# A change to a kernel

A Trainium2 kernel in Tile for eight cores. Each change is traced through the code before it is run; then its result is given, and at the end why.

## The inputs

From the reference program:

~~~python
kernel_name = 'mk_sandwich_d1_jaxref_r8_cc53a6'
~~~

The reference program's inputs, by name, type and shape, before any split over the cores:

~~~text
L0_attn_x: bfloat16 [1, 1024, 256]
L0_attn_w_norm: bfloat16 [256]
L0_attn_W_in: bfloat16 [1552, 256]
L0_attn_w_conv: bfloat16 [512, 1, 4]
L0_attn_dt_bias: bfloat16 [16]
L0_attn_A_log: bfloat16 [16]
L0_attn_W_h2i: bfloat16 [512, 16]
L0_attn_W_out: bfloat16 [256, 512]
L0_ffn_gate_w: bfloat16 [64, 256]
L0_ffn_e_bias: bfloat16 [64]
L0_ffn_w1: bfloat16 [64, 128, 256]
L0_ffn_w2: bfloat16 [64, 256, 128]
L0_ffn_shared_up_w: bfloat16 [512, 256]
L0_ffn_shared_down_w: bfloat16 [256, 512]
~~~

## The kernel

This version passes the check below.

~~~python
import concourse.bass as bass
from concourse import mybir
AF = mybir.ActivationFunctionType
ALU = mybir.AluOpType
ET = mybir.EngineType
BF = mybir.dt.bfloat16
F32 = mybir.dt.float32
F32R = mybir.dt.float32r
F16 = mybir.dt.float16
G8 = [list(range(8))]
CORES = ("core_a", "core_b", "hbm")
E1 = 1e-5
E2 = 1.1920929e-07
def input_shard_spec():
    return {
        "L0_attn_x": (None, CORES, None),
        "L0_ffn_w1": (CORES, None, None),
        "L0_ffn_w2": (CORES, None, None),
    }
def kernel(tc, ins, outs):
    nc = tc.nc
    V, S, P, T = nc.vector, nc.scalar, nc.gpsimd, nc.tensor
    a = {k.replace("L0_attn_", "").replace("L0_ffn_", ""): v for k, v in ins.items()}
    out = outs[0]
    with tc.sbuf_pool(name="sb", bufs=1) as sb, tc.psum_pool(name="pp", bufs=1) as pp, tc.tile_pool(name="dr", bufs=1, space=bass.MemoryType.DRAM) as dr, \
            tc.manual_schedule(engines={ET.Activation, ET.DVE, ET.PE, ET.SP, ET.Pool}):
        def t(name, shape, dt=F32):
            return sb.tile(shape, dt, name=name, tag=name)
        def bank(tag, shape, dt=F32):
            bank.n += 1
            return pp.tile(shape, dt, name=f"p{bank.n}", tag=tag)
        bank.n = 0
        tpn = [0]
        def tpbank(shape=(128, 8, 128)):
            tpn[0] ^= 1
            return bank(f"tp{tpn[0]}", list(shape), BF)
        def evS(d, s):
            S.copy(d, s)
        def evV(d, s):
            V.tensor_copy(d, s)
        def gather(dst, src, shared=None, **kw):
            with tc.collective(replica_groups=G8, shared_outs=[(shared if shared is not None else dst)], sems=1) as cc:
                (recv,) = cc.sems
                inc = cc.remote_dma_broadcast_einops(dst, src, remote_sem=recv, **kw)
                cc.wait_inc(recv, inc, acquire=[(shared if shared is not None else dst)])
        AG = dict(repeat="R p f -> S p R f")
        A2A = dict(rearrange="R p S f -> S p R f")
        xt = t("xt", [128, 256], BF)
        nc.sync.dma_start(out=xt[:], in_=a["x"][0, :, :])
        wdt = t("wdt", [16, 256], BF)
        S.dma_start(out=wdt[:], in_=a["W_in"][1024:1040, :])
        wnb = t("wnb", [128, 2], BF)
        S.dma_start(out=wnb[:], in_=a["w_norm"][:].rearrange("(k p) -> p k", p=128))
        S.preload_act_table_set("natural_log_exp_and_others")
        dcol = t("dcol", [16, 2], BF)
        S.dma_start(out=dcol[:, 0:1], in_=a["dt_bias"][:].unsqueeze(1))
        wxi = t("wxi", [128, 4, 256], BF)
        nc.sync.dma_start(out=wxi[:], in_=a["W_in"][512:1024, :].rearrange("(k p) d -> p k d", p=128))
        wbc = t("wbc", [128, 4, 256], BF)
        nc.sync.dma_start(out=wbc[:], in_=a["W_in"][1040:1552, :].rearrange("(k p) d -> p k d", p=128))
        wz = t("wz", [128, 4, 256], BF)
        nc.sync.dma_start(out=wz[:], in_=a["W_in"][0:512, :].rearrange("(k p) d -> p k d", p=128))
        wh = t("wh", [128, 4, 16], BF)
        nc.sync.dma_start(out=wh[:], in_=a["W_h2i"].rearrange("(k p) h -> p k h", p=128))
        wo = t("wo", [128, 2, 512], BF)
        nc.sync.dma_start(out=wo[:], in_=a["W_out"].rearrange("(k p) i -> p k i", p=128))
        pid = V.partition_id()
        identb = t("identb", [128, 128], BF)
        P.memset(identb[:], 1.0)
        P.affine_select(identb[:], identb[:], pattern=[[-1, 128]], compare_op=ALU.is_equal, fill=0.0, base=0, channel_multiplier=1)
        identf = t("identf", [128, 128])
        P.memset(identf[:], 1.0)
        cb = t("cb", [128, 3])
        P.memset(cb[:, 0:1], E1)
        P.memset(cb[:, 1:2], E1 * E2)
        P.memset(cb[:, 2:3], 1.0)
        hr = t("hr", [128, 9, 6], F16)
        P.memset(hr[:], 0.0)
        P.affine_select(identf[:], identf[:], pattern=[[-1, 128]], compare_op=ALU.is_equal, fill=0.0, base=0, channel_multiplier=1)
        wcb = t("wcb", [128, 4, 4], BF)
        P.dma_start(out=wcb[:], in_=a["w_conv"].rearrange("(k p) o t -> p k (o t)", p=128))
        rep = t("rep", [16, 2, 8, 16], BF)
        P.memset(rep[:], 1.0)
        P.affine_select(rep[:], rep[:], pattern=[[-8, 2], [-1, 8], [0, 16]], compare_op=ALU.is_equal, fill=0.0, base=0, channel_multiplier=1)
        dg = t("dg", [128, 4, 4, 128], BF)
        def diag(m0, m1):
            v = dg[:, m0:m1].rearrange("p m j f -> p (m j) f")
            P.affine_select(v, wcb[:, m0:m1, :].rearrange("p m j -> p (m j)").unsqueeze(2).broadcast_to([128, 4 * (m1 - m0), 128]),
                            pattern=[[0, 4 * (m1 - m0)], [-1, 128]], compare_op=ALU.is_equal, fill=0.0, base=0, channel_multiplier=1)
        def stats(src, nm):
            st = t("st" + nm, [128, 6])
            mv = t("mv" + nm, [128, 2])
            V.bn_stats(st[:], src)
            V.bn_aggr(mv[:], st[:])
            return mv
        def rsq(mv, nm, scale=1.0, bias=None):
            l = t("ln" + nm, [128, 1])
            r = t("rs" + nm, [128, 1])
            S.activation(l[:], mv[:, 1:2], AF.Ln, bias=cb[:, 0:1] if bias is None else bias, scale=scale)
            S.activation(r[:], l[:], AF.Exp, scale=-0.5)
            return r
        mv0 = stats(xt[:], "0")
        s0 = rsq(mv0, "0", scale=1.0 + E2, bias=cb[:, 1:2])
        r1 = rsq(mv0, "r1")
        S.dma_start(out=dcol[:, 1:2], in_=a["A_log"][:].unsqueeze(1))
        def transposes(chunks, ps=None):
            ps = tpbank() if ps is None else ps
            for i, c in enumerate(chunks):
                T.transpose(ps[:, i, :], c, identb[:])
            return ps
        def transpose_set(dst, chunks, evac):
            ps = transposes(chunks)
            evac(dst, ps[:])
        def warm(n, w=4):
            tpn[0] ^= 1
            ps = bank(f"tp{tpn[0]}", [128, w, 128])
            for i in range(n):
                T.matmul(ps[:], lhsT=identb[:], rhs=identb[:].unsqueeze(1).broadcast_to([128, w, 128]), start=True, stop=True)
        warm(4)
        psd = tpbank((128, 2, 16))
        for k in range(2):
            T.transpose(psd[:, k, :], wdt[:, k * 128:(k + 1) * 128], identb[0:16, 0:16])
        wdtT = t("wdtT", [128, 2, 16, 16], BF)
        V.tensor_copy(wdtT[:], psd[:].unsqueeze(3).broadcast_to([128, 2, 16, 16]))
        warm(2)
        xs = t("xs", [128, 256])
        V.tensor_scalar(xs[:], xt[:], mv0[:, 0:1], s0[:], op0=ALU.subtract, op1=ALU.mult)
        wn = t("wn", [128, 2])
        V.tensor_copy(wn[:], wnb[:])
        wxiT = t("wxiT", [128, 2, 4, 128], BF)
        pwx = tpbank()
        for c in range(4):
            T.transpose(pwx[:, c, :], wxi[:, c, 0:128], identb[:])
        pxT = [bank("b5", [128, 128]), bank("b1", [128, 128])]
        xnT = t("xnT", [128, 2, 131], F16)
        xnL = t("xnL", [128, 2, 128], F16)
        for k in range(2):
            T.transpose(pxT[k][:], xs[:, k * 128:(k + 1) * 128], identf[:])
        for c in range(4):
            T.transpose(pwx[:, 4 + c, :], wxi[:, c, 128:256], identb[:])
        S.activation(xnT[:, 0, 3:131], pxT[0][:], AF.Copy, scale=wn[:, 0:1])
        V.tensor_scalar(xnT[:, 1, 3:131], pxT[1][:], wn[:, 1:2], None, op0=ALU.mult)
        hs = t("hs", [128, 2, 3], F16)
        V.tensor_copy(hs[:], xnT[:, :, 128:131])
        gather(hr[:, 1:9, :], hs[:].rearrange("p a b -> p (a b)"), shared=hr[:], **AG)
        su = t("su", [128, 4, 256], BF)
        w1 = t("w1", [128, 8, 256], BF)
        w2 = t("w2", [128, 8, 2, 128], BF)
        sd = t("sd", [128, 2, 512], BF)
        for w in (w1, su, sd):
            P.memset(w[0:1, 0, 0:2], 0.0)
        P.memset(w2[0:1, 0, 0, 0:2], 0.0)
        V.tensor_copy(wxiT[:].rearrange("p k c f -> p (k c) f"), pwx[:])
        for k in (1, 0):
            V.scalar_tensor_tensor(xnL[:, k, :], pxT[k][:], wn[:, k:k + 1], xnT[:, k, 3:131], op0=ALU.mult, op1=ALU.subtract)
        diag(0, 2)
        diag(2, 4)
        hp = t("hp", [128, 2, 9])
        P.memset(hp[:], 0.0)
        zer = t("zer", [128, 128])
        P.memset(zer[:], 0.0)
        gw = t("gw", [64, 256], BF)
        nc.sync.dma_start(out=gw[:], in_=a["gate_w"][:, :])
        eb = t("eb", [128, 64], BF)
        nc.sync.dma_start(out=eb[:], in_=a["e_bias"][:].unsqueeze(0).broadcast_to([128, 64]))
        nc.sync.dma_start(out=w1[:], in_=a["w1"].rearrange("e i d -> i e d"))
        nc.sync.dma_start(out=su[:], in_=a["shared_up_w"].rearrange("(k p) d -> p k d", p=128))
        nc.sync.dma_start(out=sd[:], in_=a["shared_down_w"].rearrange("(k p) i -> p k i", p=128))
        nc.sync.dma_start(out=w2[:], in_=a["w2"].rearrange("e (p k) i -> p e k i", k=2))
        pdt = bank("b0", [128, 2, 128])
        for m in range(2):
            T.matmul(pdt[:, m, :], lhsT=rep[:, m].rearrange("p h n -> p (h n)"), rhs=dcol[:, 0:1].broadcast_to([16, 128]), start=True, stop=False)
            for k in range(2):
                T.matmul(pdt[:, m, :], lhsT=wdtT[:, k, m * 8:(m + 1) * 8, :].rearrange("p h n -> p (h n)"), rhs=xnT[:, k, 3:131], start=False, stop=(k == 1))
        pxi = [bank("b3", [128, 2, 131]), bank("b4", [128, 2, 131])]
        for m in range(4):
            for k in range(2):
                T.matmul(pxi[m // 2][:, m % 2, 3:131], lhsT=wxiT[:, k, m, :], rhs=xnT[:, k, 3:131], start=(k == 0), stop=(k == 1))
        ab = t("ab", [128, 2, 128])
        ee = t("ee", [128, 2, 128])
        ll = t("ll", [128, 2, 128])
        sp = t("sp", [128, 2, 128])
        eA = t("eA", [128, 2])
        nA = t("nA", [128, 2])
        for k in range(2):
            S.activation(ab[:, k, :], pdt[:, k, :], AF.Abs)
        for k in range(2):
            S.activation(ee[:, k, :], ab[:, k, :], AF.Exp, scale=-1.0)
        for k in range(2):
            S.activation(ll[:, k, :], ee[:, k, :], AF.Ln, bias=cb[:, 2:3])
        warm(3, 2)
        pA = bank("b2", [128, 2])
        for k in range(2):
            T.matmul(pA[:, k:k + 1], lhsT=rep[:, k].rearrange("p h n -> p (h n)"), rhs=dcol[:, 1:2], start=True, stop=True)
        V.tensor_copy(xnT[:, :, 0:3], hr[:, bass.ds(pid, 1), :].rearrange("p o (a b) -> p (o a) b", b=3))
        for m in range(4):
            for k in range(2):
                T.matmul(pxi[m // 2][:, m % 2, 0:3], lhsT=wxiT[:, k, m, :], rhs=xnT[:, k, 0:3], start=(k == 0), stop=(k == 1))
        xib = t("xib", [128, 4, 131], F16)
        S.activation(eA[:], pA[:], AF.Exp)
        V.scalar_tensor_tensor(sp[:, 0, :], pdt[:, 0, :], 0.0, ll[:, 0, :], op0=ALU.max, op1=ALU.add)
        V.tensor_scalar(nA[:], eA[:], -1.0, None, op0=ALU.mult)
        V.scalar_tensor_tensor(sp[:, 1, :], pdt[:, 1, :], 0.0, ll[:, 1, :], op0=ALU.max, op1=ALU.add)
        V.tensor_copy(xib[:, 0:2, :], pxi[0][:])
        V.tensor_copy(xib[:, 2:4, :], pxi[1][:])
        wbcT = t("wbcT", [128, 2, 4, 128], BF)
        transpose_set(wbcT[:].rearrange("p k c f -> p (k c) f"),
                      [wbc[:, c, k * 128:(k + 1) * 128] for k in range(2) for c in range(4)], evV)
        HP = t("HP", [128, 4, 128])
        dA = t("dA", [128, 2, 128])
        for k in range(2):
            S.activation(dA[:, k, :], sp[:, k, :], AF.Exp, scale=nA[:, k:k + 1])
        S.preload_act_table_set("silu_and_others")
        def proj(dst, wT):
            i = 0
            for l in range(2):
                for k in range(2):
                    T.matmul(dst, lhsT=wT(k), rhs=(xnL[:, k, :] if l else xnT[:, k, 3:131]), start=(i == 0), stop=(i == 3))
                    i += 1
        mm = t("mm", [128, 2, 128], BF)
        P.memset(mm[:], 1.0 / 32)
        for j in range(2):
            v = mm[:, j, :].rearrange("p (h n) -> p h n", n=16)
            P.affine_select(v, v, pattern=[[-32, 8], [0, 16]], compare_op=ALU.is_ge, fill=0.0, base=128 * j, channel_multiplier=1)
            P.affine_select(v, v, pattern=[[32, 8], [0, 16]], compare_op=ALU.is_ge, fill=0.0, base=31 - 128 * j, channel_multiplier=-1)
        whx = t("whx", [128, 4, 16, 16], BF)
        P.tensor_copy(whx[:], wh[:].unsqueeze(3).broadcast_to([128, 4, 16, 16]))
        warm(2, 2)
        pcv = [bank("b5", [128, 2, 128]), bank("b1", [128, 2, 128])]
        for m in range(4):
            for j in range(4):
                T.matmul(pcv[m // 2][:, m % 2, :], lhsT=dg[:, m, j, :], rhs=xib[:, m, j:j + 128], start=(j == 0), stop=(j == 3))
        sx = t("sx", [128, 4, 128], F16)
        for k in range(2):
            S.activation(sx[:, 2 * k:2 * k + 2, :], pcv[k][:], AF.Silu)
        pB = bank("b2", [128, 2, 128])
        for m in range(2):
            proj(pB[:, m, :], lambda k: wbcT[:, k, m, :])
        tB = t("tB", [128, 2, 128])
        for k in range(2):
            V.tensor_tensor_scan(HP[:, k, :], dA[:, k, :], zer[:], 1.0, op0=ALU.mult, op1=ALU.add)
        V.tensor_tensor(tB[:], sp[:], pB[:], op=ALU.mult)
        wzT = t("wzT", [128, 2, 4, 128], BF)
        pwz = transposes([wz[:, c, k * 128:(k + 1) * 128] for k in range(2) for c in range(4)])
        S.copy(wzT[:].rearrange("p k c f -> p (k c) f"), pwz[:])
        pxm = [bank("b4", [128, 128]), bank("b0", [128, 128])]
        u = t("u", [128, 2, 128])
        for k in range(2):
            for j in range(2):
                T.matmul(pxm[k][:], lhsT=mm[:, j, :], rhs=sx[:, 2 * k + j, :], start=(j == 0), stop=(j == 1))
            V.tensor_tensor(u[:, k, :], tB[:, k, :], pxm[k][:], op=ALU.mult)
        for k in range(2):
            V.tensor_tensor_scan(HP[:, 2 + k, :], dA[:, k, :], u[:, k, :], 0.0, op0=ALU.mult, op1=ALU.add)
        pl = t("pl", [128, 4])
        V.tensor_copy(pl[:], HP[:, :, 127])
        R = t("R", [128, 8, 4])
        gather(R[:], pl[:], **AG)
        ones = t("ones", [128, 128], BF)
        P.memset(ones[:], 1.0)
        tri = t("tri", [128, 128], BF)
        P.affine_select(tri[:], ones[:], pattern=[[1, 128]], compare_op=ALU.is_gt, fill=0.0, base=0, channel_multiplier=-1)
        iot = t("iot", [128, 4, 64, 2], BF)
        P.iota(iot[:], pattern=[[0, 4], [1, 64], [0, 2]], base=-64, channel_multiplier=0, allow_small_or_imprecise_dtypes=True)
        hz = t("hz", [128, 4, 258], BF)
        P.memset(hz[:], 0.0)
        whT = t("whT", [128, 2, 4, 128], F32R)
        transpose_set(whT[:].rearrange("p k c f -> p (k c) f"),
                      [whx[:, c, 8 * k:8 * k + 8, :].rearrange("p h n -> p (h n)") for k in range(2) for c in range(4)], evS)
        pC = bank("b5", [128, 2, 128])
        for m in range(2):
            proj(pC[:, m, :], lambda k: wbcT[:, k, 2 + m, :])
        gst = t("gst", [64, 6])
        V.bn_stats(gst[:], gw[:])
        gmv = t("gmv", [64, 2])
        V.bn_aggr(gmv[:], gst[:])
        xl = t("xl", [128, 256])
        V.tensor_scalar(xl[:], xt[:], mv0[:, 0:1], r1[:], op0=ALU.subtract, op1=ALU.mult)
        hc0 = t("hc0", [128, 2, 128])
        V.tensor_tensor(hc0[:], HP[:, 2:4, :], pC[:], op=ALU.mult)
        CC = t("CC", [128, 2, 128])
        V.tensor_tensor(CC[:], HP[:, 0:2, :], pC[:], op=ALU.mult)
        woT = t("woT", [128, 4, 2, 128], F32R)
        transpose_set(woT[:].rearrange("p c k f -> p (c k) f"),
                      [wo[:, k, c * 128:(c + 1) * 128] for c in range(4) for k in range(2)], evS)
        pz = bank("b3", [128, 4, 128])
        for m in range(4):
            proj(pz[:, m, :], lambda k: wzT[:, k, m, :])
        sz = t("sz", [128, 4, 128])
        S.activation(sz[:], pz[:], AF.Silu)
        S.preload_act_table_set("natural_log_exp_and_others")
        gcf = t("gcf", [64, 256])
        P.tensor_scalar(gcf[:], gw[:], gmv[:, 0:1], -1.0, op0=ALU.subtract, op1=ALU.mult)
        po = bank("b4", [128, 256])
        T.matmul(po[:], lhsT=identf[:], rhs=xl[:], start=True, stop=False)
        for k in range(2):
            V.tensor_tensor_scan(hp[:, k, 1:9], R[:, :, k], R[:, :, 2 + k], 0.0, op0=ALU.mult, op1=ALU.add)
        hin = t("hin", [128, 2])
        V.tensor_copy(hin[:], hp[:, :, bass.ds(pid, 1)].rearrange("p k o -> p (k o)"))
        hc = t("hc", [128, 2, 128], F32R)
        for k in range(2):
            V.scalar_tensor_tensor(hc[:, k, :], CC[:, k, :], hin[:, k:k + 1], hc0[:, k, :], op0=ALU.mult, op1=ALU.add)
        ebm = t("ebm", [128, 1])
        V.tensor_reduce(ebm[:], eb[:], axis=mybir.AxisListType.X, op=ALU.min)
        ebp = t("ebp", [128, 64])
        V.tensor_scalar(ebp[:], eb[:], ebm[:], 2.0 ** -10, op0=ALU.subtract, op1=ALU.add)
        pyi = [bank("b1", [128, 2, 128]), bank("b0", [128, 2, 128])]
        yg = t("yg", [128, 4, 128], F32R)
        for m in range(4):
            for k in range(2):
                T.matmul(pyi[m // 2][:, m % 2, :], lhsT=whT[:, k, m, :], rhs=hc[:, k, :], start=(k == 0), stop=(k == 1))
        w1T = t("w1T", [128, 2, 8, 128], BF)
        transpose_set(w1T[:, 0, :, :], [w1[:, e, 0:128] for e in range(8)], evS)
        for i in range(2):
            V.tensor_tensor(yg[:, 2 * i:2 * i + 2, :], pyi[i][:], sz[:, 2 * i:2 * i + 2, :], op=ALU.mult)
        for m in range(4):
            T.matmul(po[:], lhsT=yg[:, m, :], rhs=woT[:, m, :, :].rearrange("p k f -> p (k f)"), start=False, stop=(m == 3))
        pm2 = t("pm2", [128, 2])
        V.tensor_reduce(pm2[:], identf[:].rearrange("p (s e) -> p e s", e=2), axis=mybir.AxisListType.X, op=ALU.add)
        mv1 = stats(po[:], "1")
        q1 = rsq(mv1, "1")
        transpose_set(w1T[:, 1, :, :], [w1[:, e, 128:256] for e in range(8)], evS)
        x2p = t("x2p", [128, 256])
        V.scalar_tensor_tensor(x2p[:], po[:], q1[:], xt[:], op0=ALU.mult, op1=ALU.add)
        psg = bank("b2", [128, 2, 64])
        for k in range(2):
            T.transpose(psg[:, k, :], gcf[:, k * 128:(k + 1) * 128], identf[0:64, 0:64])
        gT = t("gT", [128, 2, 64], F32R)
        S.copy(gT[:], psg[:])
        warm(1)
        px2 = bank("b1", [128, 2, 128])
        for k in range(2):
            T.transpose(px2[:, k, :], x2p[:, k * 128:(k + 1) * 128], identf[:])
        mv2 = stats(x2p[:], "2")
        x2T = t("x2T", [128, 2, 128], F32R)
        V.tensor_copy(x2T[:], px2[:])
        q2 = rsq(mv2, "2")
        plg = bank("b3", [128, 64])
        for k in range(2):
            T.matmul(plg[:], lhsT=x2T[:, k, :], rhs=gT[:, k, :], start=(k == 0), stop=(k == 1))
        xn2b = t("xn2b", [128, 256], BF)
        V.tensor_scalar(xn2b[:], x2p[:], mv2[:, 0:1], q2[:], op0=ALU.subtract, op1=ALU.mult)
        xr = t("xr", [128, 8, 256], BF)
        gather(xr[:], xn2b[:], **AG)
        warm(2)
        en = t("en", [128, 64])
        S.activation(en[:], plg[:], AF.Exp, scale=q2[:])
        sco = t("sco", [128, 64])
        S.activation(sco[:], en[:], AF.Ln, bias=cb[:, 2:3])
        S.activation(sco[:], sco[:], AF.Exp, scale=-1.0)
        sc = t("sc", [128, 8, 8])
        V.tensor_tensor(sc[:].rearrange("p g e -> p (g e)"), sco[:], ebp[:], op=ALU.add)
        g8 = t("g8", [128, 8, 8])
        for g in range(8):
            V.max(g8[:, g, :], sc[:, g, :])
        gs = t("gs", [128, 8])
        V.tensor_tensor(gs[:], g8[:, :, 0], g8[:, :, 1], op=ALU.add)
        gtop = t("gtop", [128, 8])
        V.max(gtop[:], gs[:])
        mk = t("mk", [128, 8, 8])
        V.scalar_tensor_tensor(mk[:], gs[:].unsqueeze(2).broadcast_to([128, 8, 8]), gtop[:, 3:4], sc[:], op0=ALU.is_ge, op1=ALU.mult)
        etop = t("etop", [128, 8])
        mkf = mk[:].rearrange("p g e -> p (g e)")
        V.max(etop[:], mkf)
        Mv = t("Mv", [128, 8, 8], BF)
        V.tensor_scalar(Mv[:], mk[:], etop[:, 5:6], None, op0=ALU.is_ge)
        M = t("M", [128, 8, 8], BF)
        gather(M[:], Mv[:], **A2A)
        wsel = t("wsel", [128, 64])
        wsum = t("wsum", [128, 1])
        V.scalar_tensor_tensor(wsel[:], mkf, etop[:, 5:6], sco[:], op0=ALU.is_ge, op1=ALU.mult, accum_out=wsum[:])
        wden = t("wden", [128, 1])
        V.tensor_scalar(wden[:], wsum[:], 1e-20, 0.4, op0=ALU.add, op1=ALU.mult)
        wr = t("wr", [128, 1])
        V.reciprocal(wr[:], wden[:])
        gv = t("gv", [128, 8, 8], BF)
        V.tensor_scalar(gv[:].rearrange("p g e -> p (g e)"), wsel[:], wr[:], None, op0=ALU.mult)
        gr = t("gr", [128, 8, 8], BF)
        gather(gr[:], gv[:], **A2A)
        suT = t("suT", [128, 2, 4, 128], BF)
        transpose_set(suT[:].rearrange("p k c f -> p (k c) f"),
                      [su[:, c, k * 128:(k + 1) * 128] for k in range(2) for c in range(4)], evS)
        sdT = t("sdT", [128, 4, 2, 128], BF)
        transpose_set(sdT[:].rearrange("p c k f -> p (c k) f"),
                      [sd[:, k, c * 128:(c + 1) * 128] for c in range(4) for k in range(2)], evS)
        psl = bank("b5", [128, 2], BF)
        T.transpose(psl[:, 0:1], iot[0:1, 0, :, :].rearrange("p s e -> p (s e)"), identb[0:1, 0:1])
        scol = t("scol", [128, 1])
        S.copy(scol[:], psl[:, 0:1])
        psx = bank("b1", [128, 2, 128], BF)
        for k in range(2):
            T.transpose(psx[:, k, :], xn2b[:, k * 128:(k + 1) * 128], identb[:])
        xhT = t("xhT", [128, 2, 128], BF)
        S.copy(xhT[:], psx[:])
        w2T = t("w2T", [128, 8, 256], BF)
        for hf in range(2):
            transpose_set(w2T[:, 4 * hf:4 * hf + 4, :].rearrange("p e (f k) -> p e k f", k=2),
                          [w2[:, e, k, :] for e in range(4 * hf, 4 * hf + 4) for k in range(2)],
                          lambda d, p_: S.copy(d, p_.rearrange("p (e k) f -> p e k f", k=2)))
        phs = bank("b2", [128, 4, 128])
        for m in range(4):
            for k in range(2):
                T.matmul(phs[:, m, :], lhsT=suT[:, k, m, :], rhs=xhT[:, k, :], start=(k == 0), stop=(k == 1))
        ppos = bank("b1", [128, 8, 8])
        T.matmul(ppos[:], lhsT=tri[:], rhs=M[:], start=True, stop=False)
        for i in range(7):
            T.matmul(ppos[:, i + 1:8, :], lhsT=ones[:], rhs=M[:, i:i + 1, :].broadcast_to([128, 7 - i, 8]), start=False, stop=(i == 6))
        pmv = t("pmv", [128, 8, 8], BF)
        V.scalar_tensor_tensor(pmv[:], M[:], -64.0, ppos[:], op0=ALU.mult, op1=ALU.add)
        pT = tpbank((64, 128))
        T.transpose(pT[:], pmv[:].rearrange("p j e -> p (j e)"), identb[:])
        pmT = t("pmT", [64, 128], BF)
        S.copy(pmT[:], pT[:])
        pmD = dr.tile([8, 8, 128], BF, name="pmD", tag="pmD")
        nc.sync.dma_start(out=pmD[:].rearrange("e j t -> j e t"), in_=pmT[:])
        B = t("B", [128, 4, 1024], BF)
        OHT = t("OHT", [128, 4, 1024], BF)
        def bload(eng, e, t0, t1):
            eng.dma_start(out=B[e:128:2, :, t0:t1],
                          in_=pmD[:].rearrange("(c e) j t -> e c (j t)", e=2)[e, :, t0:t1].unsqueeze(0).broadcast_to([64, 4, t1 - t0]))
        bload(nc.sync, 0, 0, 256)
        bload(nc.sync, 0, 256, 512)
        bload(nc.sync, 0, 512, 1024)
        bload(nc.sync, 1, 512, 1024)
        hsr = t("hsr", [128, 4, 128], BF)
        S.activation(hsr[:], phs[:], AF.Relu)
        hsq = t("hsq", [128, 4, 128], BF)
        S.activation(hsq[:], hsr[:], AF.Square)
        OH = [[t(f"OH{h}{j}", [128, 2, 64, 2], BF) for j in range(8)] for h in range(2)]
        pxd = [[bank("b3", [128, 256]), bank("b4", [128, 256])], [bank("b5", [128, 256]), bank("b0", [128, 256])]]
        xd = [t(f"xd{h}", [128, 2, 2, 64, 2], BF) for h in range(2)]
        def oh(h, j):
            V.tensor_tensor(OH[h][j][:], iot[:, 2 * h:2 * h + 2], pmv[:, j, 4 * h:4 * h + 4].rearrange("p (c e) -> p c e", e=2).unsqueeze(2).broadcast_to([128, 2, 64, 2]), op=ALU.is_equal)
        def gat(h, j):
            for k in range(2):
                T.matmul(pxd[h][k][:], lhsT=xr[:, j, k * 128:(k + 1) * 128], rhs=OH[h][j][:].rearrange("p c s e -> p (c s e)"), start=(j == 0), stop=(j == 7))
        def xdv(h, k):
            return xd[h][:, k].rearrange("p c s e -> p (c s e)")
        def iseq(q):
            V.tensor_scalar(OHT[:, :, 256 * q:256 * q + 256], B[:, :, 256 * q:256 * q + 256], scol[:], None, op0=ALU.is_equal)
        pup0 = bank("b2", [128, 4, 64])
        pup = [pup0[:, 0:2], pup0[:, 2:4], bank("b3", [128, 2, 64])[:], bank("tp0", [128, 2, 64])[:]]
        def up(h):
            for e in range(4):
                for k in range(2):
                    T.matmul(pup[2 * h + e // 2][:, e % 2, :], lhsT=w1T[:, k, 4 * h + e, :], rhs=xd[h][:, k, e // 2, :, e % 2], start=(k == 0), stop=(k == 1))
        hr1 = t("hr1", [128, 8, 64], BF)
        hr1v = hr1[:].rearrange("p (c e) s -> p c e s", e=2)
        hzv = hz[:].rearrange("p c (e x) -> p c e x", e=2)[:, :, :, 0:128].rearrange("p c e (s t) -> p c e s t", t=2)[:, :, :, :, 0]
        pg = bank("b1", [128, 4, 2])
        def pgs(c):
            h, cc_ = c // 2, c % 2
            for j in range(8):
                T.matmul(pg[:, c, :], lhsT=OH[h][j][:].rearrange("p c s e -> p c (s e)")[:, cc_, :], rhs=gr[:, j, 2 * c:2 * c + 2], start=(j == 0), stop=(j == 7))
        pyd = [bank(b, [128, 256]) for b in ("b4", "b2", "b5", "b0")]
        def down(c):
            for e in range(2):
                T.matmul(pyd[c][:], lhsT=hz[:, c, 128 * e:128 * e + 128], rhs=w2T[:, 2 * c + e, :], start=(e == 0), stop=(e == 1))
        yd = t("yd", [128, 4, 256], BF)
        gsm = t("gsm", [128, 4, 2])
        gsl = t("gsl", [128, 4])
        for j in range(8):
            oh(0, j)
            gat(0, j)
        for k in range(2):
            S.copy(xdv(0, k), pxd[0][k][:])
        bload(P, 1, 0, 256)
        bload(P, 1, 256, 512)
        for j in range(8):
            oh(1, j)
            gat(1, j)
            if j == 3:
                up(0)
        S.activation(hr1[:, 0:4, :], pup0[:], AF.Relu)
        V.tensor_tensor(hzv[:, 0:2], hr1v[:, 0:2], hr1v[:, 0:2], op=ALU.mult)
        S.copy(xdv(1, 0), pxd[1][0][:])
        V.tensor_copy(xdv(1, 1), pxd[1][1][:])
        iseq(0)
        for c in range(3):
            pgs(c)
        up(1)
        pgs(3)
        for c in (2, 3):
            S.activation(hr1[:, 2 * c:2 * c + 2, :], pup[c], AF.Relu)
        V.tensor_tensor(gsm[:], pg[:], pm2[:].unsqueeze(1).broadcast_to([128, 4, 2]), op=ALU.mult)
        V.tensor_tensor(gsl[:], gsm[:, :, 0], gsm[:, :, 1], op=ALU.add)
        for c in (2, 3):
            V.tensor_tensor(hzv[:, c], hr1v[:, c], hr1v[:, c], op=ALU.mult)
        DS = (0, 128, 208, 256)
        NP = 3
        dw = [DS[h + 1] - DS[h] for h in range(NP)]
        part = [t(f"part{h}", [128, 8, dw[h]], BF) for h in range(NP)]
        rr = [t(f"rr{h}", [128, 8, dw[h]], BF) for h in range(NP)]
        def sct(dst, h, j, c):
            T.matmul(dst, lhsT=OHT[:, c, 128 * j:128 * j + 128], rhs=yd[:, c, DS[h]:DS[h + 1]], start=(c == 0), stop=(c == 3))
        for c in range(4):
            down(c)
        for c in (0, 1, 3):
            S.activation(yd[:, c, :], pyd[c][:], AF.Copy, scale=gsl[:, c:c + 1])
        iseq(1)
        V.tensor_scalar(yd[:, 2, :], pyd[2][:], gsl[:, 2:3], None, op0=ALU.mult)
        pe = [bank(b, [128, dw[0]]) for b in ("b1", "b3", "tp1", "tp0")]
        for c0 in (0, 2):
            for j in range(4):
                for c in (c0, c0 + 1):
                    sct(pe[j][:], 0, j, c)
        iseq(2)
        iseq(3)
        for j in range(4):
            (evV if j % 2 else evS)(part[0][:, j, :], pe[j][:])
        tags = iter(("b4", "b2", "b5", "b0", "b1", "b3", "tp0", "tp1", "b4"))
        for h, groups in enumerate((((4, 6), (6, 7), (7, 8)), ((0, 4), (4, 7), (7, 8)), ((0, 4), (4, 7), (7, 8)))):
            for g, (j0, j1) in enumerate(groups):
                po2 = bank(next(tags), [128, j1 - j0, dw[h]])
                for j in range(j0, j1):
                    for c in range(4):
                        sct(po2[:, j - j0, :], h, j, c)
                (evV if g % 2 else evS)(part[h][:, j0:j1, :], po2[:])
        with tc.collective(replica_groups=G8, shared_outs=[r[:] for r in rr], sems=NP) as cc:
            rs = cc.sems
            incs = [cc.remote_dma_broadcast_einops(rr[h][:], part[h][:], remote_sem=rs[h], **A2A) for h in range(NP)]
            for h in range(NP):
                cc.wait_inc(rs[h], incs[h], acquire=[rr[h][:]])
        mr = t("mr", [128, 1])
        V.tensor_tensor(mr[:], mv1[:, 0:1], q1[:], op=ALU.mult)
        x2 = t("x2", [128, 256])
        V.tensor_scalar(x2[:], x2p[:], mr[:], None, op0=ALU.subtract)
        st3 = t("st3", [128, NP, 6])
        pacc = [bank(b, [128, w]) for b, w in zip(("b2", "b5", "b0"), dw)]
        sdf = sdT[:].rearrange("p c k f -> p c (k f)")
        for h in range(NP):
            for m in range(4):
                T.matmul(pacc[h][:], lhsT=hsq[:, m, :], rhs=sdf[:, m, DS[h]:DS[h + 1]], start=(m == 0), stop=False)
        for h in range(NP):
            for j in range(8):
                T.matmul(pacc[h][:], lhsT=identb[:], rhs=rr[h][:, j, :], start=False, stop=(j == 7))
            V.bn_stats(st3[:, h, :], pacc[h][:])
        mv3 = t("mv3", [128, 2])
        V.bn_aggr(mv3[:], st3[:].rearrange("p h s -> p (h s)"))
        q3 = rsq(mv3, "3")
        fl = t("fl", [128, 256])
        fo = t("fo", [128, 256], BF)
        for h in range(NP):
            V.tensor_scalar(fl[:, DS[h]:DS[h + 1]], pacc[h][:], mv3[:, 0:1], None, op0=ALU.subtract)
        V.scalar_tensor_tensor(fo[:], fl[:], q3[:], x2[:], op0=ALU.mult, op1=ALU.add)
        fin = t("fin", [128, 8, 256], BF)
        FS = (0, 32, 72, 108, 128)
        fv = [fin[FS[i]:FS[i + 1]] for i in range(4)]
        with tc.collective(replica_groups=G8, shared_outs=fv, sems=4) as cc:
            fs = cc.sems
            inc = [cc.remote_dma_broadcast_einops(fv[i], fo[FS[i]:FS[i + 1], :], remote_sem=fs[i], **AG) for i in range(4)]
            for i in range(4):
                cc.wait_inc(fs[i], inc[i], acquire=[fv[i]])
        ov = out[0].rearrange("(r p) f -> p r f", p=128)
        for i in range(4):
            (S if i % 2 else nc.sync).dma_start(out=ov[FS[i]:FS[i + 1]], in_=fv[i])
~~~

## The check

Each version is built for the chip and then run in the instruction-level simulator with its race detector on. The run must end, and the outputs must be finite and agree with the reference within bounds. A version can fail by a data race, a semaphore race, a deadlock, NaN or inf, wrong values, a read of memory that it has not written, or a refusal by the build. The simulator fills memory that was never written with NaN and refuses most reads of bytes that still belong to an earlier tile. Tile gives a tile its slot at its first write; tiles of one tag take their slots in the order in which the code first writes them, while other ready work may be reordered; a deadlock over slots is found when the kernel is built.

## Change 1, to the kernel above

~~~diff
--- before.py
+++ after.py
@@ -446,11 +446,11 @@
         hr1 = t("hr1", [128, 8, 64], BF)
         hr1v = hr1[:].rearrange("p (c e) s -> p c e s", e=2)
         hzv = hz[:].rearrange("p c (e x) -> p c e x", e=2)[:, :, :, 0:128].rearrange("p c e (s t) -> p c e s t", t=2)[:, :, :, :, 0]
-        pg = bank("b1", [128, 4, 2])
+        pg = [bank("b1", [128, 2, 2]), bank("tp1", [128, 2, 2])]
         def pgs(c):
             h, cc_ = c // 2, c % 2
             for j in range(8):
-                T.matmul(pg[:, c, :], lhsT=OH[h][j][:].rearrange("p c s e -> p c (s e)")[:, cc_, :], rhs=gr[:, j, 2 * c:2 * c + 2], start=(j == 0), stop=(j == 7))
+                T.matmul(pg[h][:, cc_, :], lhsT=OH[h][j][:].rearrange("p c s e -> p c (s e)")[:, cc_, :], rhs=gr[:, j, 2 * c:2 * c + 2], start=(j == 0), stop=(j == 7))
         pyd = [bank(b, [128, 256]) for b in ("b4", "b2", "b5", "b0")]
         def down(c):
             for e in range(2):
@@ -458,6 +458,9 @@
         yd = t("yd", [128, 4, 256], BF)
         gsm = t("gsm", [128, 4, 2])
         gsl = t("gsl", [128, 4])
+        def gsum(h):
+            V.tensor_tensor(gsm[:, 2 * h:2 * h + 2], pg[h][:], pm2[:].unsqueeze(1).broadcast_to([128, 2, 2]), op=ALU.mult)
+            V.tensor_tensor(gsl[:, 2 * h:2 * h + 2], gsm[:, 2 * h:2 * h + 2, 0], gsm[:, 2 * h:2 * h + 2, 1], op=ALU.add)
         for j in range(8):
             oh(0, j)
             gat(0, j)
@@ -474,6 +477,7 @@
         V.tensor_tensor(hzv[:, 0:2], hr1v[:, 0:2], hr1v[:, 0:2], op=ALU.mult)
         S.copy(xdv(1, 0), pxd[1][0][:])
         V.tensor_copy(xdv(1, 1), pxd[1][1][:])
+        gsum(0)
         iseq(0)
         for c in range(3):
             pgs(c)
@@ -481,10 +485,9 @@
         pgs(3)
         for c in (2, 3):
             S.activation(hr1[:, 2 * c:2 * c + 2, :], pup[c], AF.Relu)
-        V.tensor_tensor(gsm[:], pg[:], pm2[:].unsqueeze(1).broadcast_to([128, 4, 2]), op=ALU.mult)
-        V.tensor_tensor(gsl[:], gsm[:, :, 0], gsm[:, :, 1], op=ALU.add)
         for c in (2, 3):
             V.tensor_tensor(hzv[:, c], hr1v[:, c], hr1v[:, c], op=ALU.mult)
+        gsum(1)
         DS = (0, 128, 208, 256)
         NP = 3
         dw = [DS[h + 1] - DS[h] for h in range(NP)]
@@ -498,7 +501,7 @@
             S.activation(yd[:, c, :], pyd[c][:], AF.Copy, scale=gsl[:, c:c + 1])
         iseq(1)
         V.tensor_scalar(yd[:, 2, :], pyd[2][:], gsl[:, 2:3], None, op0=ALU.mult)
-        pe = [bank(b, [128, dw[0]]) for b in ("b1", "b3", "tp1", "tp0")]
+        pe = [bank(b, [128, dw[0]]) for b in ("b1", "b3", "tp0", "tp1")]
         for c0 in (0, 2):
             for j in range(4):
                 for c in (c0, c0 + 1):
@@ -541,9 +544,10 @@
         fo = t("fo", [128, 256], BF)
         for h in range(NP):
             V.tensor_scalar(fl[:, DS[h]:DS[h + 1]], pacc[h][:], mv3[:, 0:1], None, op0=ALU.subtract)
-        V.scalar_tensor_tensor(fo[:], fl[:], q3[:], x2[:], op0=ALU.mult, op1=ALU.add)
+        for d0, d1 in ((0, DS[2]), (DS[2], 256)):
+            V.scalar_tensor_tensor(fo[:, d0:d1], fl[:, d0:d1], q3[:], x2[:, d0:d1], op0=ALU.mult, op1=ALU.add)
         fin = t("fin", [128, 8, 256], BF)
-        FS = (0, 32, 72, 108, 128)
+        FS = (0, 40, 64, 104, 128)
         fv = [fin[FS[i]:FS[i + 1]] for i in range(4)]
         with tc.collective(replica_groups=G8, shared_outs=fv, sems=4) as cc:
             fs = cc.sems
~~~

### Trace

1. The diff, hunk by hunk.
 - `pg` changes from one [128,4,2] tile on tag b1 to a list: `bank("b1", [128, 2, 2])` and `bank("tp1", [128, 2, 2])`. `pgs(c)` now writes `pg[h][:, cc_, :]`.
 - A new `gsum(h)` reads `pg[h]` and `pm2`, and writes `gsm` and `gsl` columns 2h to 2h+1.
 - `gsum(0)` goes in after the `xdv(1, 1)` copy and before `iseq(0)`.
 - The two full-width VectorE operations on `pg` and `gsm` go away, and `gsum(1)` follows the `hzv` products.
 - The `pe` tags become b1, b3, tp0, tp1.
 - `fo` is written by two instructions, columns 0:208 and 208:256.
 - `FS` becomes (0, 40, 64, 104, 128).

2. Indices of the split. For c=0, h=0 and cc_=0, so the target is `pg[0][:,0,:]`. For c=1 it is `pg[0][:,1,:]`. For c=2, h=1 and cc_=0, giving `pg[1][:,0,:]`, and for c=3 it is `pg[1][:,1,:]`. The gate operand `gr[:, j, 2 * c:2 * c + 2]` keeps its global c. Each output is [128,2], matching the rhs width of 2. The columns `gsum` writes are 0:2 for h=0 and 2:4 for h=1, which cover all four `gsl` scalars. The split itself is consistent.

3. Legality of `gsum`. `pg[h]` is the only PSUM input; `pm2` is in SBUF, broadcast to [128,2,2]. The Trainium skill's PSUM page allows VectorE at most one tensor input from PSUM, so the operand placement is legal. `pm2` was written much earlier by `V.tensor_reduce(pm2[:], identf...)`. No fault in the operand kinds.

4. Accumulation in the two banks. Within `pg[0]`, c=0 runs j=0..7 to its end before c=1 starts with `start=True` in the same bank. That start clears written bits over the bank, but c=0 is already complete and its data stays. For `pg[1]`, c=2 closes before c=3 opens; `up(1)` lies between them and writes `pup[2]` on b3 and `pup[3]` on tp0, not tp1. Accumulation survives.

5. Tag tp1. Is it free for `pg[1]`? The toggles run: warm(4) tp1, psd tp0, warm(2) tp1, pwx tp0, warm(3,2) tp1, wbcT tp0, warm(2,2) tp1, pwz tp0, whT tp1, woT tp0, the two w1T halves tp1 and tp0, warm(1) tp1, warm(2) tp0, suT tp1, sdT tp0, w2T tp1 and tp0, pT tp1. The last tp1 tile before `pg[1]` is therefore `pT`, whose only reader is `S.copy(pmT[:], pT[:])`, issued long before. `pgs(2)` then takes the slot without a cycle. The next tp1 tile is `pe[3]`, first written after `gsum(1)` has been issued on VectorE. The slot chain on tp1 closes.

6. Tag tp0. `pe[2]` now takes it after `pup[3]`. The reader of `pup[3]` is the Relu for c=3, issued on ScalarE before the down phase; its product feeds `hz` for c=3, which `down(3)` needs before any `sct`. The tp0 hand-over is ordered.

7. Position of `gsum(0)`. Question: who writes `pg[0]` before VectorE reads it? The program from the first gather onward is:
 - `for j in range(8): oh(0, j); gat(0, j)` writes `pxd[0]`, on b3 and b4.
 - `oh(1, j); gat(1, j)` writes `pxd[1]`, on b5 and b0; at j=3 `up(0)` writes `pup0`, on b2.
 - The Relu, the `hzv` product and the `xdv(1, ·)` copies follow.
 - `gsum(0)` reads `pg[0][:]`.
 - `iseq(0)`.
 - `for c in range(3): pgs(c)` makes the first writes of `pg[0]`, at c=0 and c=1.
 The only function that writes `pg` is `pgs`, and its first call stands after `gsum(0)`. In the old code the read of `pg[:]` stood after `pgs(3)`, so every writer preceded it.

8. Could scheduling turn the order round? The kernel runs inside `tc.manual_schedule` with all five engines listed. Even without that, dependencies come from the order of accesses in the code: at `gsum(0)` the tile `pg[0]` has no recorded writer, so there is no read-after-write edge to wait on. The later `pgs(0)` matmul gets a write-after-read edge against `gsum(0)`, which fixes the wrong order rather than mending it. VectorE's queue is FIFO, so `gsum(0)` is also ahead of `iseq(0)` and `gsum(1)`.

9. What bytes does that read meet? Tag b1 was last held by `ppos`, a [128,8,8] tile read into `pmv`. `pg[0]` gets its slot only at its first write, the `pgs(0)` matmul with j=0. The read of [128,2,2] therefore names a tile without written content, over a bank whose bytes are those of `ppos`. The simulator does not let such bytes pass as `pg[0]`. Were they let through, `gsl` columns 0 and 1 would hold position counts instead of gates, and nothing rewrites those columns, so `yd` for c=0 and c=1 would be wrong. The read of an unwritten tile comes first.

10. Remaining places. The `fo` split at DS[2]=208 covers 0:208 and 208:256 with matching slices of `fl` and `x2`, so every column of `fo` is written before the final collective. `FS` gives pieces of 40, 24, 40 and 24 partitions that tile 0..128 without gap; source, destination and output slices all use the same `FS`, and each piece has its own semaphore. These are DMA accesses only, so no compute operand starts at partition 40 or 104. Both places are sound.

11. Weighing. The splits of `pg`, the tags, `fo` and `FS` hold. The early `gsum(0)` reads `pg[0]` before any matmul has written it, on every schedule, because the code order itself puts the read first. The forecast is a refused read of a tile not yet written; a build-time objection to a tile without a slot is the lesser alternative.

Verdict before the run: it reads memory that it has not written, or goes out of bounds (chance of passing: 3 in 100).

### Result

The version read memory that it had not written, or went out of bounds.

~~~text
concourse.bass_interp.WorkerFailure: Worker process crashed during simulation: 1 (exit code 1), 2 (exit code 1), 3 (exit code 1), 4 (exit code 1), 5 (exit code 1), 6 (exit code 1), 7 (exit code 1), 8 (exit code 1)
Worker 1 raised RuntimeError: Attempt to read data for psum tensor p50_691 (id: 50) accessed memory that's potentially conflicting with
- p41_638 (line 31, id: 41)
(The other workers' errors are in this exception's `raised`, and on stderr.)
~~~

## Trying a fix

Steps 7 and 9 found it: `p50_691` is the fiftieth bank, `pg[0]` on b1, and `p41_638` is `ppos`, b1's previous tile. Worker 1's read is `gsum(0)`. It must follow `pgs(0)` and `pgs(1)`; placing it after that loop keeps the split.

~~~diff
--- before.py
+++ after.py
@@ -478,8 +478,8 @@
         S.copy(xdv(1, 0), pxd[1][0][:])
         V.tensor_copy(xdv(1, 1), pxd[1][1][:])
-        gsum(0)
         iseq(0)
         for c in range(3):
             pgs(c)
+        gsum(0)
         up(1)
         pgs(3)
~~~

Both halves of `pg[0]` are now written before `gsum(0)` reads them, and `gsum(1)` already follows `pgs(3)`. The matmuls of `pgs` need `OH` and `gr`, nothing later on VectorE, so no waiting cycle arises. The next b1 tile, `pe[0]`, is first written after that read in code order. What remains is a fault hidden behind the first in the tag swap or the new `FS` pieces; both appear consistent. Chance of passing: 93 in 100.

The patched version passed the check.

The pass confirms that `gsum(0)` after the `pgs` loop reads `pg[0]` once it is written; the patched version was not run on a chip. It cures the fault by moving one call. `gsum(0)` now stands behind `iseq(0)` on VectorE, but still before `up(1)` and `pgs(3)`, so the early half sum is kept. The tag swap, the `fo` split and the new `FS` passed only together with it.

## Why change 1 failed

A tile gets its slot at its first write, and the simulator refuses most reads of bytes that still belong to an earlier tile; both rules are stated with the check. Before the change the full-width read of `pg[:]` stood after `pgs(3)`, behind every writer, and that order alone protected these lines.

A chip would be harmed too (not run). By the code, `gsl` columns 0 and 1 would take leftover position counts in place of gates.

The trace in hindsight. Step 7 decided it: listing the program order put `gsum(0)` ahead of the first `pgs`. Step 9 named the leftover tile as well, "Tag b1 was last held by `ppos`", and a recount of the banks agrees.

The result settles the doubt left in step 11: the build accepted the program and the simulator refused the read. The patched version keeps the `pg` split, the tp0/tp1 swap, the `fo` split and the new `FS`, and its pass agrees with steps 4, 5, 6 and 10 in the simulator.

To carry over. When a change moves a read of a tile earlier, for example of one half after a split, check that every write which gives the read its values still stands before it in code order; otherwise the read meets bytes that those writes have not yet made, here those of the previous tile of the same tag.
